# A change to a kernel

A Trainium2 kernel in raw Bass. Each change is traced through the code before it is run; then its result is given, and at the end why.

## The kernel

This version passes the check below. Parts that the changes do not touch are left out, as marked.

~~~python
import math
from contextlib import ExitStack
import concourse.bass as bass
from concourse import mybir
F32 = mybir.dt.float32
U32 = mybir.dt.uint32
ALU = mybir.AluOpType
ACT = mybir.ActivationFunctionType
AX = mybir.AxisListType
P = 128
EPS = 1e-5
BIG = 3.0e38
MASKED = -1.0e30
TOP = 2
def build(nc, x, ctx_in, fside, wqkv, head_affine, rope, wo1, bo, wq2, wk2, wv2, wo2, gate_w, gate_up_w, down_w, out):
    B, S, D = x.shape
    H = 16
    HD = D // H
    E2 = wq2.shape[1]
    HD2 = E2 // H
    T = S // P
    KD = D // P
    SLOT = 32
# ... lines 24 to 27 left out
    NE, _, F2 = gate_up_w.shape
    F = F2 // 2
    FT = F // P
    NT = B * T
    SCALE1 = 1.0 / math.sqrt(HD)
    x_v = x.rearrange("b (t p) d -> b p t d", p=P)
    c_v = ctx_in.rearrange("b (t p) d -> b p t d", p=P)
# ... lines 35 to 47 stand in the diff
            def sa(name, shape, dt=F32):
                return att.enter_context(nc.sbuf_tensor(name, shape, dt))
            w_qkv = sa("w_qkv", [P, KD, 3 * D])
            w_o1 = sa("w_o1", [P, G1, D])
            w_q2 = sa("w_q2", [P, KD, E2])
            w_k2 = sa("w_k2", [P, KD, E2])
            w_v2 = sa("w_v2", [P, KD, E2])
            w_o2 = sa("w_o2", [P, G2, D])
            w_g = sa("w_g", [P, KD, NE])
            b_o = sa("b_o", [P, D])
# ... lines 58 to 67 left out
            xn = sa("xn", [P, T, D])
            xT = sa("xT", [P, KD, S])
# ... lines 70 to 84 left out
            s_sb = sa("s_sb", [P, 3, S])
            p_sb = sa("p_sb", [P, 3, S])
            pT = sa("pT", [P, 2, T, S])
            negmax = sa("negmax", [P, H * T])
            psum_row = sa("psum_row", [P, H * T])
            pinv = sa("pinv", [P, H * T])
            logit = sa("logit", [P, T, NE])
            top = sa("top", [P, T, 8])
            topi = sa("topi", [P, T, 8], U32)
            topf = sa("topf", [P, T, 8])
# ... lines 95 to 103 stand in the diff
                    sp.dma_start(w_qkv[:], wqkv.rearrange("(k p) n -> p k n", p=P)).then_inc(loaded, 16)
                    sp.dma_start(w_k2[:], wk2.rearrange("(k p) n -> p k n", p=P)).then_inc(loaded, 16)
                    sp.dma_start(w_v2[:], wv2.rearrange("(k p) n -> p k n", p=P)).then_inc(loaded, 16)
                    sp.dma_start(w_q2[:], wq2.rearrange("(k p) n -> p k n", p=P)).then_inc(loaded, 16)
                    sp.dma_start(w_o1[:], wo1.rearrange("(g p) n -> p g n", p=P)).then_inc(loaded, 16)
                    sp.dma_start(w_o2[:], wo2.rearrange("(g p) n -> p g n", p=P)).then_inc(loaded, 16)
                    sp.dma_start(w_g[:], gate_w.rearrange("(k p) n -> p k n", p=P)).then_inc(loaded, 16)
                    sp.dma_start(b_o[:], bo.partition_broadcast(P)).then_inc(loaded, 16)
                    for i in range(2):
                        sp.dma_start(affine[:, 2 * i:2 * i + 2, :].rearrange("p a d -> p (a d)"),
                                     head_affine[2 * i:2 * i + 2, :].rearrange("a d -> (a d)").partition_broadcast(P)
                                     ).then_inc(loaded, 16)
                    for i in range(2):
                        sp.dma_start(cs[:, :, i, :], rope[i].rearrange("(t p) d -> p t d", p=P)).then_inc(loaded, 16)
                    sp.wait_ge(loaded, 16 * LOADS)
                @block.gpsimd
                def _(pool):
                    pool.memset(ident[:], 0.0).then_inc(pool_set, 1)
                    pool.memset(causal[:], 0.0).then_inc(pool_set, 1)
                    pool.memset(half_neg[:], -0.5).then_inc(pool_set, 1)
                    pool.memset(qk_pad[:], 0.0).then_inc(pool_set, 1)
# ... lines 125 to 136 stand in the diff
                    HH = HD // 2
                    n = 0
                    for i in range(2):
                        for (dst, src, rotated) in ((gcos, i, False), (gsin, i, True), (bsum, 2 + i, False),
                                                    (btmp, 2 + i, True)):
                            if not rotated:
                                nc.vector.tensor_tensor(dst[:, :, i, :], cs[:, :, 0, :],
                                                        affine[:, src:src + 1, :].to_broadcast([P, T, HD]),
                                                        ALU.mult).then_inc(tab, 1)
# ... lines 146 to 157 left out
            def layernorm(dve, pool, src, steps, pool_done, done, first_wait):
                if dve is not None:
# ... lines 160 to 165 left out
                    dve.wait_ge(steps, 2 * T)
                    nc.vector.tensor_scalar(rstd[:], mv[:, :, 1], EPS, None, ALU.add).then_inc(steps, 1)
                    dve.wait_ge(pool_done, 1)
                    for t in range(T):
                        nc.vector.tensor_scalar(xn[:, t, :], src(t), mv[:, t, 0:1], rstd[:, t:t + 1],
                                                ALU.subtract, ALU.mult).then_inc(done, 1)
# ... lines 172 to 177 stand in the diff
                        nc.semaphore("produced") as produced, nc.semaphore("evacuated") as evacuated, \
                        nc.semaphore("head_steps") as head_steps, nc.semaphore("head_root") as head_root, \
                        nc.semaphore("roped") as roped, nc.semaphore("v_copied") as v_copied, nc.Block() as block:
                    N_CT, N_K2, N_XT, N_QKV, N_V2, N_QK1 = KD, G2, KD, 2 * T, 2 * T, 2 * G1
                    AT_K2 = N_CT
                    AT_XT = AT_K2 + N_K2
# ... lines 184 to 187 left out
                    def _(sp):
                        one = bass.ds(b, 1)
                        sp.dma_start(cb[:], c_v[one].rearrange("a p t d -> p (a t) d")).then_inc(c_in, 16)
                        sp.dma_start(xb[:], x_v[one].rearrange("a p t d -> p (a t) d")).then_inc(x_in, 16)
                        sp.dma_start(mb[:], m_v[one].rearrange("a p t d -> p (a t) d")).then_inc(m_in, 16)
                        sp.wait_ge(m_in, 16)
                    @block.tensor
                    def _(pe):
# ... lines 196 to 200 left out
                        for k in range(KD):
                            for t in range(T):
                                mm = nc.tensor.transpose(bank[:, n % 8, t * P:(t + 1) * P], cb[:, t, k * P:(k + 1) * P], ident[:])
# ... lines 204 to 206 left out
                        for j in range(G2):
                            free(n)
                            for k in range(KD):
                                mm = nc.tensor.matmul(bank[:, n % 8, :], w_k2[:, k, j * P:(j + 1) * P], cT[:, k, :],
# ... lines 211 to 213 left out
                        for k in range(KD):
                            free(n)
                            for t in range(T):
                                if k == 0:
                                    pe.wait_ge(xn_ready, t + 1)
                                mm = nc.tensor.transpose(bank[:, n % 8, t * P:(t + 1) * P], xn[:, t, k * P:(k + 1) * P], ident[:])
# ... lines 220 to 273 left out
                    def _(dve):
# ... lines 275 to 277 left out
                        def step(ins):
                            nonlocal n
                            n += 1
                            ins.then_inc(head_steps, 1)
                            dve.wait_ge(head_steps, n)
                        HH = HD // 2
# ... lines 284 to 317 left out
                    def _(pool):
                        layernorm(None, pool, None, steps, root, None, None)
                        pool.wait_ge(head_steps, 4 * T + 2)
                        nc.gpsimd.tensor_tensor(hstd[:], hvar[:], half_neg[:, 0:T * 2 * H].rearrange("p (t h) -> p t h", t=T),
                                                ALU.pow).then_inc(head_root, 1)
                nc.all_engine_barrier(sems_to_clear=range(x_in.num, v_copied.num + 1))
                def attention(name, causal_mode):
# ... lines 325 to 332 left out
                    with nc.semaphore(name + "_scored") as scored, nc.semaphore(name + "_masked") as masked, \
                            nc.semaphore(name + "_exped") as exped, nc.semaphore(name + "_inverted") as inverted, \
                            nc.semaphore(name + "_normed") as normed, nc.semaphore(name + "_turned") as turned, \
                            nc.semaphore(name + "_moved_act") as moved_act, nc.semaphore(name + "_moved_dve") as moved_dve, \
                            nc.semaphore(name + "_valued") as valued, nc.semaphore(name + "_stored") as stored, nc.Block() as block:
# ... lines 338 to 355 left out
                            def turn(u):
                                pe.wait_ge(normed, u + 1)
                                if u >= 3:
                                    a, d = moves_before(u - 2)
                                    pe.wait_ge(moved_act, a) if a else None
                                    pe.wait_ge(moved_dve, d) if d else None
                                for kt in range(keys(u) // P):
                                    mm = nc.tensor.transpose(bank[:, 3 + u % 3, kt * P:(kt + 1) * P],
                                                             p_sb[:, u % 3, kt * P:(kt + 1) * P], ident[:])
                                mm.then_inc(turned, 1)
# ... lines 366 to 447 left out
                        def _(pool):
                            for u in range(U):
                                pool.wait_ge(inverted, u + 1)
                                n = keys(u)
                                nc.gpsimd.tensor_scalar(p_sb[:, u % 3, 0:n], p_sb[:, u % 3, 0:n], pinv[:, u:u + 1], 1.0,
                                                        ALU.mult, ALU.mult).then_inc(normed, 1)
                    nc.all_engine_barrier(sems_to_clear=range(scored.num, stored.num + 1))
                attention("self", True)
                with nc.semaphore("biased") as biased, nc.semaphore("projected") as projected, \
                        nc.semaphore("added") as added, nc.semaphore("m_steps") as steps, nc.semaphore("m_root") as root, \
                        nc.semaphore("m_xn_ready") as xn_ready, nc.semaphore("m_produced") as produced, \
                        nc.semaphore("m_evacuated") as evacuated, nc.Block() as block:
                    @block.gpsimd
                    def _(pool):
                        for t in range(T):
                            nc.gpsimd.tensor_tensor(xb[:, t, :], xb[:, t, :], b_o[:], ALU.add).then_inc(biased, 1)
                        layernorm(None, pool, None, steps, root, None, None)
                    @block.tensor
                    def _(pe):
                        for t in range(T):
                            for g in range(G1):
                                mm = nc.tensor.matmul(bank[:, t, 0:D], o1T[:, g, t * P:(t + 1) * P], w_o1[:, g, :],
                                                      start=(g == 0), stop=(g == G1 - 1))
                            mm.then_inc(projected, 1)
                        for k in range(KD):
                            for t in range(T):
                                if k == 0:
                                    pe.wait_ge(xn_ready, t + 1)
                                mm = nc.tensor.transpose(bank[:, 4 + k, t * P:(t + 1) * P], xn[:, t, k * P:(k + 1) * P], ident[:])
# ... lines 477 to 479 left out
                        for j in range(G2):
                            if j >= 4:
                                pe.wait_ge(evacuated, KD + j - 3)
                            for k in range(KD):
                                mm = nc.tensor.matmul(bank[:, j % 4, :], w_q2[:, k, j * P:(j + 1) * P], xT[:, k, :],
# ... lines 485 to 487 left out
                    def _(dve):
                        for t in range(T):
                            dve.wait_ge(projected, t + 1)
                            dve.wait_ge(biased, t + 1)
                            nc.vector.tensor_tensor(xb[:, t, :], bank[:, t, 0:D], xb[:, t, :], ALU.add).then_inc(added, 1)
                        layernorm(dve, None, lambda t: xb[:, t, :], steps, root, xn_ready, lambda t: dve.wait_ge(added, t + 1))
                    @block.scalar
                    def _(act):
                        for k in range(KD):
                            act.wait_ge(produced, k + 1)
                            nc.scalar.copy(xT[:, k, :], bank[:, 4 + k, :]).then_inc(evacuated, 1)
                        for j in range(G2):
                            act.wait_ge(produced, KD + j + 1)
                            nc.scalar.copy(q2T[:, j, :], bank[:, j % 4, :]).then_inc(evacuated, 1)
                nc.all_engine_barrier(sems_to_clear=range(biased.num, evacuated.num + 1))
                attention("cross", False)
                with nc.semaphore("r_projected") as projected, nc.semaphore("r_added") as added, \
# ... lines 505 to 522 stand in the diff
                            for j in range(G2):
                                mm = nc.tensor.matmul(bank[:, t, 0:D], o2T[:, j, t * P:(t + 1) * P], w_o2[:, j, :],
                                                      start=(j == 0), stop=(j == G2 - 1))
                            mm.then_inc(projected, 1)
                        for k in range(KD):
                            for t in range(T):
                                if k == 0:
                                    pe.wait_ge(xn_ready, t + 1)
                                mm = nc.tensor.transpose(bank[:, 4 + k, t * P:(t + 1) * P], xn[:, t, k * P:(k + 1) * P], ident[:])
                            mm.then_inc(produced, 1)
                        pe.wait_ge(evacuated, KD)
                        for t in range(T):
                            for k in range(KD):
# ... lines 536 to 541 stand in the diff
                            act.wait_ge(produced, k + 1)
                            nc.scalar.copy(xT[:, k, :], bank[:, 4 + k, :]).then_inc(evacuated, 1)
                        act.wait_ge(picked, 3)
                        for t in range(T):
                            nc.scalar.activation(ew[:, t, :], top[:, t, 0:TOP], ACT.Exp, bias=ntop[:, t:t + 1], scale=1.0
                                                 ).then_inc(exped, 1)
                    @block.vector
                    def _(dve):
# ... lines 550 to 554 left out
                        def step(ins):
                            nonlocal n
                            n += 1
                            ins.then_inc(picked, 1)
                            dve.wait_ge(picked, n)
                        dve.wait_ge(logits, 1)
                        step(nc.vector.tensor_copy(logit[:].rearrange("p t e -> p (t e)"), bank[:, 6, 0:T * NE]))
                        for t in range(T):
                            nc.vector.max(top[:, t, :], logit[:, t, :])
                        step(nc.vector.drain())
                        step(nc.vector.tensor_scalar(ntop[:], top[:, :, 0], -1.0, None, ALU.mult))
                        for t in range(T):
# ... lines 567 to 682 stand in the diff
    import numpy as np
    import concourse.bacc as bacc
    from concourse.bass_utils import run_bass_kernel_spmd
    x = np.asarray(x)
    B, S, D = x.shape
    HD = D // 16
    as_np = lambda a: np.ascontiguousarray(np.asarray(a))
    theta = np.arange(S)[:, None] * np.exp(-np.arange(0, HD, 2) / HD * math.log(10000.0))[None, :]
    cos, sin = np.repeat(np.cos(theta), 2, axis=1), np.repeat(np.sin(theta), 2, axis=1)
# ... lines 692 to 709 left out
~~~

## The check

Each version is built for the chip and then run in the instruction-level simulator with its race detector on. The run must end, and the outputs must be finite and agree with the reference within bounds. A version can fail by a data race, a semaphore race, a deadlock, NaN or inf, wrong values, a read of memory that it has not written, or a refusal by the build. The simulator fills memory that was never written with NaN and refuses most reads of bytes that still belong to an earlier tile.

## Change 1, to the kernel above

~~~diff
--- before.py
+++ after.py
@@ -35,13 +35,24 @@
     m_v = fside.rearrange("b o (t p) k -> b p (o t) k", p=P)
     out_b = out.rearrange("b (t p) d -> b p t d", p=P)
     out_v = out.rearrange("b (t p) d -> p (b t) d", p=P)
-    xT_dram = nc.dram_tensor("xT_dram", [B, P, KD, S], F32, kind="Internal").ap()
+    TILES = (B * S * TOP + NE * (P - 1)) // P
+    TILES += TILES % 2
+    SPARE_TILES = TILES - B * S * TOP // P
+    REGION = B * S + P
+    SPARE = NE * REGION
+    ROWS = SPARE + SPARE_TILES * P
+    xs_dram = nc.dram_tensor("xs_dram", [ROWS, D], F32, kind="Internal").ap()
+    ys_dram = nc.dram_tensor("ys_dram", [TILES * P, D], F32, kind="Internal").ap()
     with ExitStack() as ctx:
         def sb(name, shape, dt=F32):
             return ctx.enter_context(nc.sbuf_tensor(name, shape, dt))
         bank = ctx.enter_context(nc.psum_tensor("bank", [P, 8, 512], F32))
-        comb = sb("comb", [P, NT, NE])
+        share = sb("share", [P, NT, TOP])
+        choice = sb("choice", [P, TOP, NT, NE])
+        xs_row = sb("xs_row", [P, TOP, NT])
+        used = sb("used", [P, NE])
         ident = sb("ident", [P, P])
+        zeros = sb("zeros", [P, D])
         half_neg = sb("half_neg", [P, 64 * 2 * 2])
         expert_no = sb("expert_no", [P, NE])
         with ExitStack() as att:
@@ -95,9 +106,21 @@
             ntop = sa("ntop", [P, T])
             ew = sa("ew", [P, T, TOP])
             esum = sa("esum", [P, T])
-            pick = sa("pick", [P, T, NE])
+            chosen = sa("chosen", [P, TOP, T, NE])
+            either = sa("either", [P, T, NE])
+            total = sa("total", [P, T, NE])
+            rank = sa("rank", [P, T, NE])
+            picked_row = sa("picked_row", [P, TOP, T, NE])
+            slot_f = sa("slot_f", [P, TOP, T])
+            before = sa("before", [P, P])
+            ones = sa("ones", [P, P])
+            region = sa("region", [P, NE])
+            pad_f = sa("pad_f", [P, NE])
+            pad_row = sa("pad_row", [P, NE], U32)
+            lane = sa("lane", [P, 1])
+            batch_slot = sa("batch_slot", [P, TOP, T], U32)
             with nc.semaphore("loaded") as loaded, nc.semaphore("pool_set") as pool_set, \
-                    nc.semaphore("tab") as tab, nc.Block() as block:
+                    nc.semaphore("spare_zeroed") as spare_zeroed, nc.semaphore("tab") as tab, nc.Block() as block:
                 LOADS = 12
                 @block.sync
                 def _(sp):
@@ -125,12 +148,25 @@
                     pool.memset(v_pad[:], 0.0).then_inc(pool_set, 1)
                     pool.iota(expert_no[:], [[1, NE]], base=0, channel_multiplier=0,
                               allow_small_or_imprecise_dtypes=True).then_inc(pool_set, 1)
-                    pool.wait_ge(pool_set, 6)
+                    pool.iota(region[:], [[REGION, NE]], base=0, channel_multiplier=0,
+                              allow_small_or_imprecise_dtypes=True).then_inc(pool_set, 1)
+                    pool.iota(lane[:], [[0, 1]], base=0, channel_multiplier=1,
+                              allow_small_or_imprecise_dtypes=True).then_inc(pool_set, 1)
+                    pool.memset(before[:], 1.0).then_inc(pool_set, 1)
+                    pool.memset(ones[:], 1.0).then_inc(pool_set, 1)
+                    pool.memset(zeros[:], 0.0).then_inc(pool_set, 1)
+                    pool.memset(used[:], 0.0).then_inc(pool_set, 1)
+                    pool.wait_ge(pool_set, 12)
+                    pool.affine_select(out=before[:], in_=before[:], compare_op=ALU.is_gt, fill=0.0, base=0,
+                                       pattern=[[1, P]], channel_multiplier=-1).then_inc(pool_set, 1)
                     pool.affine_select(out=ident[:], in_=ident[:], compare_op=ALU.not_equal, fill=1.0, base=0,
                                        pattern=[[-1, P]], channel_multiplier=1).then_inc(pool_set, 1)
                     pool.affine_select(out=causal[:], in_=causal[:], compare_op=ALU.is_ge, fill=MASKED, base=S,
                                        pattern=[[-1, 2 * S]], channel_multiplier=1).then_inc(pool_set, 1)
-                    pool.wait_ge(pool_set, 8)
+                    pool.wait_ge(pool_set, 15)
+                    for i in range(SPARE_TILES):
+                        pool.dma_start(xs_dram[SPARE + i * P:SPARE + (i + 1) * P, :], zeros[:]).then_inc(spare_zeroed, 16)
+                    pool.wait_ge(spare_zeroed, 16 * SPARE_TILES)
                 @block.vector
                 def _(dve):
                     dve.wait_ge(loaded, 16 * LOADS)
@@ -172,6 +208,7 @@
                 else:
                     pool.wait_ge(steps, 2 * T + 1)
                     nc.gpsimd.tensor_tensor(rstd[:], rstd[:], half_neg[:, 0:T], ALU.pow).then_inc(pool_done, 1)
+            scattered = att.enter_context(nc.semaphore("scattered"))
             with nc.Fori(0, B) as b:
                 with nc.semaphore("x_in") as x_in, nc.semaphore("c_in") as c_in, nc.semaphore("m_in") as m_in, \
                         nc.semaphore("steps") as steps, nc.semaphore("root") as root, nc.semaphore("xn_ready") as xn_ready, \
@@ -505,18 +542,25 @@
                         nc.semaphore("r_steps") as steps, nc.semaphore("r_root") as root, nc.semaphore("r_xn_ready") as xn_ready, \
                         nc.semaphore("r_produced") as produced, nc.semaphore("r_evacuated") as evacuated, \
                         nc.semaphore("r_logits") as logits, nc.semaphore("r_picked") as picked, \
-                        nc.semaphore("r_exped") as exped, nc.semaphore("r_saved") as saved, nc.Block() as block:
+                        nc.semaphore("r_exped") as exped, nc.semaphore("r_chosen") as chosen_ready, \
+                        nc.semaphore("r_ranked") as ranked, nc.semaphore("r_slotted") as slotted, \
+                        nc.semaphore("r_saved") as saved, nc.Block() as block:
                     @block.sync
                     def _(sp):
                         one = bass.ds(b, 1)
                         sp.wait_ge(added, T)
                         sp.dma_start(out_b[one].rearrange("a p t d -> p (a t) d"), xb[:]).then_inc(saved, 16)
-                        sp.wait_ge(evacuated, KD)
-                        sp.dma_start(xT_dram[one].rearrange("a p k s -> p (a k) s"), xT[:]).then_inc(saved, 16)
-                        sp.wait_ge(saved, 32)
+                        sp.wait_ge(saved, 16)
                     @block.gpsimd
                     def _(pool):
                         layernorm(None, pool, None, steps, root, None, None)
+                        pool.wait_ge(slotted, 1)
+                        for t in range(T):
+                            for j in range(TOP):
+                                pool.indirect_dma_start(
+                                    out=xs_dram, out_offset=bass.IndirectOffsetOnAxis(ap=batch_slot[:, j, t:t + 1], axis=0),
+                                    in_=xn[:, t, :], in_offset=None).then_inc(scattered, 16)
+                        pool.wait_ge(scattered, 16 * T * TOP * b + 16 * T * TOP)
                     @block.tensor
                     def _(pe):
                         for t in range(T):
@@ -536,6 +580,10 @@
                                 mm = nc.tensor.matmul(bank[:, 6, t * NE:(t + 1) * NE], xT[:, k, t * P:(t + 1) * P], w_g[:, k, :],
                                                       start=(k == 0), stop=(k == KD - 1))
                         mm.then_inc(logits, 1)
+                        pe.wait_ge(chosen_ready, 1)
+                        flat = either[:].rearrange("p t e -> p (t e)")
+                        nc.tensor.matmul(bank[:, 7, 0:T * NE], before[:], flat, start=True, stop=True)
+                        nc.tensor.matmul(bank[:, 5, 0:T * NE], ones[:], flat, start=True, stop=True).then_inc(ranked, 1)
                     @block.scalar
                     def _(act):
                         for k in range(KD):
@@ -567,116 +615,280 @@
                             nc.vector.max_index(topi[:, t, :], top[:, t, :], logit[:, t, :])
                         step(nc.vector.drain())
                         step(nc.vector.tensor_copy(topf[:], topi[:]))
+                        for j in range(TOP):
+                            for t in range(T):
+                                nc.vector.tensor_scalar(chosen[:, j, t, :], expert_no[:], topf[:, t, j:j + 1], None, ALU.is_equal)
+                        step(nc.vector.drain())
+                        nc.vector.tensor_tensor(either[:], chosen[:, 0], chosen[:, 1], ALU.add).then_inc(chosen_ready, 1)
                         dve.wait_ge(exped, T)
                         step(nc.vector.tensor_tensor(esum[:], ew[:, :, 0], ew[:, :, 1], ALU.add))
                         step(nc.vector.reciprocal(esum[:], esum[:]))
-                        step(nc.vector.tensor_tensor(ew[:], ew[:], esum[:, :, None].to_broadcast([P, T, TOP]), ALU.mult))
-                        for t in range(T):
-                            step(nc.vector.tensor_scalar(pick[:, t, :], expert_no[:], topf[:, t, 0:1], ew[:, t, 0:1],
-                                                         ALU.is_equal, ALU.mult))
-                            step(nc.vector.tensor_scalar(logit[:, t, :], expert_no[:], topf[:, t, 1:2], ew[:, t, 1:2],
-                                                         ALU.is_equal, ALU.mult))
-                        step(nc.vector.tensor_tensor(comb[:, bass.ds(b * T, T), :], pick[:], logit[:], ALU.add))
+                        nc.vector.tensor_tensor(share[:, bass.ds(b * T, T), :], ew[:], esum[:, :, None].to_broadcast([P, T, TOP]),
+                                                ALU.mult)
+                        dve.wait_ge(ranked, 1)
+                        step(nc.vector.tensor_copy(total[:].rearrange("p t e -> p (t e)"), bank[:, 5, 0:T * NE]))
+                        for t in range(T):
+                            step(nc.vector.tensor_tensor(rank[:, t, :], used[:], region[:], ALU.add))
+                            step(nc.vector.tensor_tensor(used[:], used[:], total[:, t, :], ALU.add))
+                        step(nc.vector.tensor_tensor(rank[:].rearrange("p t e -> p (t e)"), bank[:, 7, 0:T * NE],
+                                                     rank[:].rearrange("p t e -> p (t e)"), ALU.add))
+                        for j in range(TOP):
+                            step(nc.vector.tensor_tensor(picked_row[:, j], chosen[:, j], rank[:], ALU.mult))
+                            step(nc.vector.tensor_reduce(slot_f[:, j, :], picked_row[:, j], AX.X, ALU.add))
+                        nc.vector.tensor_copy(batch_slot[:], slot_f[:]).then_inc(slotted, 1)
+                        nc.vector.tensor_copy(xs_row[:, :, bass.ds(b * T, T)], slot_f[:])
+                        for j in range(TOP):
+                            nc.vector.tensor_copy(choice[:, j, bass.ds(b * T, T), :], chosen[:, j])
                 nc.all_engine_barrier(sems_to_clear=range(projected.num, saved.num + 1))
+            with nc.semaphore("pad_steps") as pad_steps, nc.semaphore("pad_ready") as pad_ready, \
+                    nc.semaphore("padded") as padded, nc.Block() as block:
+                @block.vector
+                def _(dve):
+                    nc.vector.tensor_tensor(pad_f[:], used[:], region[:], ALU.add).then_inc(pad_steps, 1)
+                    dve.wait_ge(pad_steps, 1)
+                    nc.vector.tensor_scalar(pad_f[:], pad_f[:], lane[:], None, ALU.add).then_inc(pad_steps, 1)
+                    dve.wait_ge(pad_steps, 2)
+                    nc.vector.tensor_copy(pad_row[:], pad_f[:]).then_inc(pad_ready, 1)
+                @block.gpsimd
+                def _(pool):
+                    pool.wait_ge(pad_ready, 1)
+                    for e in range(NE):
+                        pool.indirect_dma_start(
+                            out=xs_dram, out_offset=bass.IndirectOffsetOnAxis(ap=pad_row[:, e:e + 1], axis=0),
+                            in_=zeros[:], in_offset=None).then_inc(padded, 16)
+                    pool.wait_ge(padded, 16 * NE)
         with ExitStack() as moe:
             def sm(name, shape, dt=F32):
                 return moe.enter_context(nc.sbuf_tensor(name, shape, dt))
             x_all = sm("x_all", [P, NT, D])
-            xT_all = sm("xT_all", [P, KD, B * S])
-            with nc.semaphore("back") as back, nc.Block() as block:
+            w_gu = sm("w_gu", [P, NE * KD, F2])
+            w_dn = sm("w_dn", [P, NE * FT, D])
+            tiles_f = sm("tiles_f", [P, NE])
+            tiles_i = sm("tiles_i", [P, NE], U32)
+            ends = sm("ends", [P, NE])
+            tile_no = sm("tile_no", [P, TILES])
+            past = sm("past", [P, TILES, NE])
+            skipped = sm("skipped", [P, TILES, NE])
+            t_expert = sm("t_expert", [P, TILES])
+            t_start = sm("t_start", [P, TILES])
+            t_row = sm("t_row", [P, TILES])
+            expert_of = sm("expert_of", [P, TILES], U32)
+            row_of = sm("row_of", [P, TILES], U32)
+            shift = sm("shift", [P, NE])
+            shifted = sm("shifted", [P, NT, NE])
+            ys_row_f = sm("ys_row_f", [P, TOP, NT])
+            ys_row = sm("ys_row", [P, TOP, NT], U32)
+            xs = sm("xs", [P, 2, D])
+            xsT = sm("xsT", [P, 2, KD * P])
+            sil = sm("sil", [P, 2, F])
+            hid = sm("hid", [P, 2, F])
+            hidT = sm("hidT", [P, 2, F])
+            ys = sm("ys", [P, 2, D])
+            with ExitStack() as sems:
+                def sem(name):
+                    return sems.enter_context(nc.semaphore(name))
+                w_in, map_steps, map_ready, no_set = sem("w_in"), sem("map_steps"), sem("map_ready"), sem("no_set")
+                loaded = [sem("loaded0"), sem("loaded1")]
+                stored = [sem("stored0"), sem("stored1")]
+                turned, xsT_ready, gated, upped = sem("e_turned"), sem("xsT_ready"), sem("gated"), sem("upped")
+                silued, hidden, h_turned, hidT_ready = sem("silued"), sem("hidden"), sem("h_turned"), sem("hidT_ready")
+                downed, ys_ready = sem("downed"), sem("ys_ready")
+                block = sems.enter_context(nc.Block())
+                XT_BANK, GATE_BANK, UP_BANK, HT_BANK, DOWN_BANK = 0, 1, 3, 5, 6
+                PAIRS = TILES // 2
                 @block.sync
                 def _(sp):
-                    sp.dma_start(x_all[:], out_v).then_inc(back, 16)
+                    sp.dma_start(w_gu[:], gate_up_w.rearrange("e (k p) f -> p (e k) f", p=P)).then_inc(w_in, 16)
+                    sp.dma_start(w_dn[:], down_w.rearrange("e (k p) f -> p (e k) f", p=P)).then_inc(w_in, 16)
+                    sp.dma_start(x_all[:], out_v).then_inc(w_in, 16)
+                    for q in range(2):
+                        sp.sem_inc(stored[q], 16)
+                    with sp.Fori(0, PAIRS) as it:
+                        for q in range(2):
+                            sp.wait_ge(ys_ready, 2 * it + q + 3)
+                            sp.dma_start(ys_dram[bass.ds((2 * it + q) * P, P), :], ys[:, q, :]).then_inc(stored[q], 16)
+                    for q in range(2):
+                        sp.wait_ge(stored[q], 16 * (PAIRS + 1))
+                @block.gpsimd
+                def _(pool):
+                    pool.iota(tile_no[:], [[1, TILES]], base=0, channel_multiplier=0,
+                              allow_small_or_imprecise_dtypes=True).then_inc(no_set, 1)
+                    pool.wait_ge(map_ready, 1)
+                    def load(i, q):
+                        row = pool.value_load(row_of[0:1, bass.ds(i, 1)], min_val=0, max_val=ROWS - P)
+                        pool.dma_start(xs[:, q, :], xs_dram[bass.ds(row, P), :]).then_inc(loaded[q], 16)
+                    load(0, 0)
+                    load(1, 1)
+                    with pool.Fori(0, PAIRS - 1) as it:
+                        for q in range(2):
+                            pool.wait_ge(turned, 2 * it + q + 1)
+                            load(2 * it + q + 2, q)
+                @block.tensor
+                def _(pe):
+                    def turn(i, q):
+                        pe.wait_ge(loaded[q], 16 * i)
+                        for k in range(KD):
+                            mm = nc.tensor.transpose(bank[:, XT_BANK, k * P:(k + 1) * P], xs[:, q, k * P:(k + 1) * P], ident[:])
+                        mm.then_inc(turned, 1)
+                    def expert(i):
+                        return pe.value_load(expert_of[0:1, bass.ds(i, 1)], min_val=0, max_val=NE - 1)
+                    def widen(q, e, first_bank, column, done):
+                        for k in range(KD):
+                            mm = nc.tensor.matmul(bank[:, first_bank + q, :], xsT[:, q, k * P:(k + 1) * P],
+                                                  w_gu[:, bass.ds(e * KD + k, 1), column:column + F].rearrange("p a f -> p (a f)"),
+                                                  start=(k == 0), stop=(k == KD - 1))
+                        mm.then_inc(done, 1)
+                    def turn_hidden(i, q):
+                        pe.wait_ge(hidden, i + 2)
+                        for f in range(FT):
+                            mm = nc.tensor.transpose(bank[:, HT_BANK, f * P:(f + 1) * P], hid[:, q, f * P:(f + 1) * P], ident[:])
+                        mm.then_inc(h_turned, 1)
+                    def down(i, q, e):
+                        pe.wait_ge(hidT_ready, i + 1)
+                        pe.wait_ge(ys_ready, i + 1)
+                        for f in range(FT):
+                            mm = nc.tensor.matmul(bank[:, DOWN_BANK + q, 0:D], hidT[:, q, f * P:(f + 1) * P],
+                                                  w_dn[:, bass.ds(e * FT + f, 1), :].rearrange("p a d -> p (a d)"),
+                                                  start=(f == 0), stop=(f == FT - 1))
+                        mm.then_inc(downed, 1)
+                    pe.wait_ge(map_ready, 1)
+                    turn(1, 0)
+                    pe.wait_ge(xsT_ready, 1)
+                    pe.wait_ge(w_in, 48)
+                    e = expert(0)
+                    widen(0, e, GATE_BANK, 0, gated)
+                    turn(1, 1)
+                    widen(0, e, UP_BANK, F, upped)
+                    def tile_step(it, j, last=False):
+                        i = 2 * it + j
+                        q, r = j, 1 - j
+                        e, e_next = expert(i), expert(i + 1)
+                        pe.wait_ge(xsT_ready, i + 2)
+                        widen(r, e_next, GATE_BANK, 0, gated)
+                        turn_hidden(i, q)
+                        if not last:
+                            turn(it + 2, q)
+                        widen(r, e_next, UP_BANK, F, upped)
+                        down(i, q, e)
+                    with pe.Fori(0, PAIRS - 1) as it:
+                        tile_step(it, 0)
+                        tile_step(it, 1)
+                    tile_step(PAIRS - 1, 0, last=True)
+                    turn_hidden(TILES - 1, 1)
+                    down(TILES - 1, 1, expert(TILES - 1))
+                @block.scalar
+                def _(act):
+                    def move_x(i, q):
+                        act.wait_ge(turned, i + 1)
+                        nc.scalar.copy(xsT[:, q, :], bank[:, XT_BANK, 0:KD * P]).then_inc(xsT_ready, 1)
+                    def silu(i, q):
+                        act.wait_ge(gated, i + 1)
+                        act.wait_ge(hidden, i)
+                        nc.scalar.activation(sil[:, q, :], bank[:, GATE_BANK + q, :], ACT.Silu).then_inc(silued, 1)
+                    def move_y(it, j):
+                        act.wait_ge(downed, 2 * it + j + 1)
+                        act.wait_ge(stored[j], 16 * it + 16)
+                        nc.scalar.copy(ys[:, j, :], bank[:, DOWN_BANK + j, 0:D]).then_inc(ys_ready, 1)
+                    act.sem_inc(ys_ready, 2)
+                    move_x(0, 0)
+                    act.wait_ge(gated, 1)
+                    nc.scalar.activation(sil[:, 0, :], bank[:, GATE_BANK, :], ACT.Silu).then_inc(silued, 1)
+                    move_x(1, 1)
+                    with act.Fori(0, PAIRS - 1) as it:
+                        for j in range(2):
+                            silu(2 * it + j + 1, 1 - j)
+                            move_x(2 * it + j + 2, j)
+                            move_y(it, j)
+                    silu(TILES - 1, 1)
+                    move_y(PAIRS - 1, 0)
+                    move_y(PAIRS - 1, 1)
+                @block.vector
+                def _(dve):
+                    n = 0
+                    def step(ins):
+                        nonlocal n
+                        n += 1
+                        ins.then_inc(map_steps, 1)
+                        dve.wait_ge(map_steps, n)
+                    LOG_P = P.bit_length() - 1
+                    step(nc.vector.tensor_scalar(tiles_f[:], used[:], float(P - 1), None, ALU.add))
+                    step(nc.vector.tensor_copy(tiles_i[:], tiles_f[:]))
+                    step(nc.vector.tensor_scalar(tiles_i[:], tiles_i[:], LOG_P, None, ALU.logical_shift_right))
+                    step(nc.vector.tensor_copy(tiles_f[:], tiles_i[:]))
+                    step(nc.vector.tensor_copy(ends[:], tiles_f[:]))
+                    for e in range(1, NE):
+                        step(nc.vector.tensor_tensor(ends[:, e:e + 1], ends[:, e:e + 1], ends[:, e - 1:e], ALU.add))
+                    dve.wait_ge(no_set, 1)
+                    shape = [P, TILES, NE]
+                    step(nc.vector.tensor_tensor(past[:], tile_no[:, :, None].to_broadcast(shape), ends[:, None, :].to_broadcast(shape),
+                                                 ALU.is_ge))
+                    step(nc.vector.tensor_reduce(t_expert[:], past[:], AX.X, ALU.add))
+                    step(nc.vector.tensor_tensor(skipped[:], past[:], tiles_f[:, None, :].to_broadcast(shape), ALU.mult))
+                    step(nc.vector.tensor_reduce(t_start[:], skipped[:], AX.X, ALU.add))
+                    step(nc.vector.tensor_tensor(t_row[:], tile_no[:], t_start[:], ALU.subtract))
+                    step(nc.vector.tensor_scalar(t_row[:], t_row[:], float(P), None, ALU.mult))
+                    step(nc.vector.scalar_tensor_tensor(t_row[:], t_expert[:], float(REGION), t_row[:], ALU.mult, ALU.add))
+                    step(nc.vector.tensor_scalar(t_expert[:], t_expert[:], float(NE - 1), None, ALU.min))
+                    step(nc.vector.tensor_copy(expert_of[:], t_expert[:]))
+                    step(nc.vector.tensor_copy(row_of[:], t_row[:]))
+                    dve.sem_inc(map_ready, 1)
+                    dve.sem_inc(hidden, 1)
+                    def multiply(i, q):
+                        dve.wait_ge(silued, i + 1)
+                        dve.wait_ge(upped, i + 1)
+                        nc.vector.tensor_tensor(hid[:, q, :], bank[:, UP_BANK + q, :], sil[:, q, :], ALU.mult).then_inc(hidden, 1)
+                    def move_hidden(i, q):
+                        dve.wait_ge(h_turned, i + 1)
+                        nc.vector.tensor_copy(hidT[:, q, :], bank[:, HT_BANK, :]).then_inc(hidT_ready, 1)
+                    multiply(0, 0)
+                    with dve.Fori(0, PAIRS - 1) as it:
+                        for j in range(2):
+                            move_hidden(2 * it + j, j)
+                            multiply(2 * it + j + 1, 1 - j)
+                    move_hidden(TILES - 2, 0)
+                    multiply(TILES - 1, 1)
+                    move_hidden(TILES - 1, 1)
+                    step(nc.vector.tensor_tensor(shift[:], ends[:], tiles_f[:], ALU.subtract))
+                    step(nc.vector.tensor_scalar(shift[:], shift[:], float(P), None, ALU.mult))
+                    step(nc.vector.scalar_tensor_tensor(shift[:], expert_no[:], -float(REGION), shift[:], ALU.mult, ALU.add))
+                    for j in range(TOP):
+                        step(nc.vector.tensor_tensor(shifted[:], choice[:, j], shift[:, None, :].to_broadcast([P, NT, NE]), ALU.mult))
+                        step(nc.vector.tensor_reduce(ys_row_f[:, j, :], shifted[:], AX.X, ALU.add))
+                        step(nc.vector.tensor_tensor(ys_row_f[:, j, :], ys_row_f[:, j, :], xs_row[:, j, :], ALU.add))
+                    nc.vector.tensor_copy(ys_row[:], ys_row_f[:])
+            nc.all_engine_barrier()
+            RING = 4
+            yg = sm("yg", [P, RING, TOP, D])
+            with ExitStack() as sems:
+                def sem(name):
+                    return sems.enter_context(nc.semaphore(name))
+                gathered = [sem(f"gathered{i}") for i in range(RING)]
+                combined, out_done = sem("combined"), sem("out_done")
+                block = sems.enter_context(nc.Block())
+                @block.gpsimd
+                def _(pool):
+                    for t in range(NT):
+                        if t >= RING:
+                            pool.wait_ge(combined, TOP * (t - RING + 1))
+                        for j in range(TOP):
+                            pool.indirect_dma_start(
+                                out=yg[:, t % RING, j, :], out_offset=None, in_=ys_dram,
+                                in_offset=bass.IndirectOffsetOnAxis(ap=ys_row[:, j, t:t + 1], axis=0)).then_inc(gathered[t % RING], 16)
+                @block.vector
+                def _(dve):
+                    for t in range(NT):
+                        dve.wait_ge(gathered[t % RING], 16 * TOP * (t // RING + 1))
+                        for j in range(TOP):
+                            if j:
+                                dve.wait_ge(combined, TOP * t + j)
+                            nc.vector.scalar_tensor_tensor(x_all[:, t, :], yg[:, t % RING, j, :], share[:, t, j:j + 1],
+                                                           x_all[:, t, :], ALU.mult, ALU.add).then_inc(combined, 1)
+                @block.sync
+                def _(sp):
                     for b in range(B):
-                        sp.dma_start(xT_all[:, :, b * S:(b + 1) * S], xT_dram[b]).then_inc(back, 16)
-                    sp.wait_ge(back, 16 * (B + 1))
-            nc.all_engine_barrier()
-            w_gu = sm("w_gu", [P, 2, KD, F2])
-            w_dn = sm("w_dn", [P, 2, FT, D])
-            sil = sm("sil", [P, 2, S])
-            hid = sm("hid", [P, 2, FT, S])
-            gu_v = gate_up_w.rearrange("e (k p) f -> e p k f", p=P)
-            dn_v = down_w.rearrange("e (k p) f -> e p k f", p=P)
-            PAIR = 2
-            NU = PAIR * B * FT
-            ND = PAIR * B * T
-            with nc.Fori(0, NE // PAIR) as pair:
-                with nc.semaphore("w_in0") as w_in0, nc.semaphore("w_in1") as w_in1, nc.semaphore("gated") as gated, \
-                        nc.semaphore("silued") as silued, nc.semaphore("hidden") as hidden, nc.semaphore("downed") as downed, \
-                        nc.semaphore("summed") as summed, nc.Block() as block:
-                    w_in = [w_in0, w_in1]
-                    @block.sync
-                    def _(sp):
-                        for i in range(PAIR):
-                            one = bass.ds(pair * PAIR + i, 1)
-                            sp.dma_start(w_gu[:, i], gu_v[one].rearrange("a p k f -> p (a k) f")).then_inc(w_in[i], 16)
-                            sp.dma_start(w_dn[:, i], dn_v[one].rearrange("a p k f -> p (a k) f")).then_inc(w_in[i], 16)
-                    @block.tensor
-                    def _(pe):
-                        def up(u):
-                            i, c, f = u // (B * FT), u // FT % B, u % FT
-                            if c == 0 and f == 0:
-                                pe.wait_ge(w_in[i], 32)
-                            if u >= 2:
-                                pe.wait_ge(hidden, u - 1)
-                            for part in range(2):
-                                for k in range(KD):
-                                    mm = nc.tensor.matmul(bank[:, 2 * (u % 2) + part, :],
-                                                          w_gu[:, i, k, part * F + f * P:part * F + (f + 1) * P],
-                                                          xT_all[:, k, c * S:(c + 1) * S], start=(k == 0), stop=(k == KD - 1))
-                            mm.then_inc(gated, 1)
-                        def down(chunk):
-                            i = chunk // B
-                            pe.wait_ge(hidden, (chunk + 1) * FT)
-                            for t in range(T):
-                                d = chunk * T + t
-                                if d >= 4:
-                                    pe.wait_ge(summed, d - 3)
-                                for f in range(FT):
-                                    mm = nc.tensor.matmul(bank[:, 4 + d % 4, 0:D], hid[:, chunk % 2, f, t * P:(t + 1) * P],
-                                                          w_dn[:, i, f, :], start=(f == 0), stop=(f == FT - 1))
-                                mm.then_inc(downed, 1)
-                        for u in range(NU + 1):
-                            if u < NU:
-                                up(u)
-                            if u >= FT and u % FT == 0:
-                                down(u // FT - 1)
-                    @block.scalar
-                    def _(act):
-                        for u in range(NU):
-                            act.wait_ge(gated, u + 1)
-                            if u >= 2:
-                                act.wait_ge(hidden, u - 1)
-                            nc.scalar.activation(sil[:, u % 2, :], bank[:, 2 * (u % 2), :], ACT.Silu).then_inc(silued, 1)
-                    @block.vector
-                    def _(dve):
-                        def multiply(u):
-                            chunk = u // FT
-                            dve.wait_ge(silued, u + 1)
-                            if chunk >= 2:
-                                dve.wait_ge(downed, (chunk - 1) * T)
-                            nc.vector.tensor_tensor(hid[:, chunk % 2, u % FT, :], bank[:, 2 * (u % 2) + 1, :], sil[:, u % 2, :],
-                                                    ALU.mult).then_inc(hidden, 1)
-                        def add(d):
-                            i, tile = divmod(d, NT)
-                            dve.wait_ge(downed, d + 1)
-                            if i == 1 and tile == 0:
-                                dve.wait_ge(summed, NT)
-                            nc.vector.scalar_tensor_tensor(
-                                x_all[:, tile, :], bank[:, 4 + d % 4, 0:D], comb[:, tile, bass.ds(pair * PAIR + i, 1)],
-                                x_all[:, tile, :], ALU.mult, ALU.add).then_inc(summed, 1)
-                        for u in range(NU + 2):
-                            if u < NU:
-                                multiply(u)
-                            if u >= FT + 1 and (u - 1) % FT == 0:
-                                for t in range(T):
-                                    add(((u - 1) // FT - 1) * T + t)
-                nc.all_engine_barrier(sems_to_clear=range(w_in0.num, summed.num + 1))
-        with nc.semaphore("out_done") as out_done, nc.Block() as block:
-            @block.sync
-            def _(sp):
-                sp.dma_start(out_v, x_all[:]).then_inc(out_done, 16)
-                sp.wait_ge(out_done, 16)
+                        sp.wait_ge(combined, TOP * T * (b + 1))
+                        sp.dma_start(out_v[:, b * T:(b + 1) * T, :], x_all[:, b * T:(b + 1) * T, :]).then_inc(out_done, 16)
+                    sp.wait_ge(out_done, 16 * B)
 def kernel(x, ctx_1024, fside_Bx1xSxS2_0, L0_attn_Wq, L0_attn_Wk, L0_attn_Wv, L0_attn_q_gamma, L0_attn_q_beta,
            L0_attn_k_gamma, L0_attn_k_beta, L0_attn_Wo, L0_attn_bo, L0_xattn_Wq, L0_xattn_Wk, L0_xattn_Wv, L0_xattn_Wo,
            L0_ffn_gate_w, L0_ffn_gate_up_w, L0_ffn_down_w):
~~~

### Trace

**1. The diff, hunk by hunk.**
- DRAM: `xT_dram` goes; `xs_dram [ROWS, D]` and `ys_dram [TILES*P, D]` come. New SBUF: `share`, `choice`, `xs_row`, `used`, `zeros`.
- Attention scope: `pick` goes; `chosen`, `either`, `total`, `rank`, `picked_row`, `slot_f`, `before`, `ones`, `region`, `pad_*`, `lane`, `batch_slot` come.
- Set-up: six more Pool fills, `pool_set` 12 then 15, spare tiles zeroed on `spare_zeroed`.
- `scattered` is allocated outside the batch loop.
- Router: `xT` store removed, two count matmuls in banks 7 and 5, row computation, indirect scatter of `xn`.
- Pad block: zero rows after each expert's rows.
- Expert phase: a tile map, then a five-engine pipeline on banks 0 to 7.
- Final phase: gather through a ring of 4, combine, store per batch.

**2. Set-up counts.** The old code waited for 6 fills, then 8. Six are added: `region`, `lane`, `before`, `ones`, `zeros`, `used`, giving 12; three `affine_select` instructions give 15. The spare DMAs read `zeros` after 15, and Pool waits `16 * SPARE_TILES`. `before` keeps 1 where m - p > 0, so the matmul gives out[m] = count of p < m, an exclusive prefix.

**3. Banks 7 and 5 in the router.** Might bank 5 still hold a transpose? PE has passed `pe.wait_ge(evacuated, KD)` before the logits, so ScalarE has read every bank 4+k. `either` is complete by `chosen_ready`, and the `chosen` writes by `step(nc.vector.drain())`. `ranked` sits on the second matmul; the Trainium skill's tensor engine page says matmuls complete in program order, so it covers both. VectorE reads one PSUM operand per instruction.

**4. Row numbers.** For t=0, `rank` = used + region, and `used` grows by `total` under a `step`; for t=1 it starts after tile 0's tokens. The bank 7 prefix is then added. An expert receives at most B*S tokens, and REGION = B*S + P, so rows plus 128 pad rows stay in the region. The values are small integers in fp32. The indices of one DMA are distinct.

**5. The scatter.** `xn` rows were written before the logits that `slotted` depends on. Pool waits `16 * T * TOP * b + 16 * T * TOP`: 16·T·TOP on trip 0, twice that on trip 1. Is `scattered` cleared midway? It is allocated before `x_in`, outside the printed clear range `x_in.num` to `v_copied.num`. The full total is awaited before the barrier, so the next batch cannot overwrite `xn` early. The scatters' destination rows do not overlap.

**6. Writes without an increment.** `share`, `xs_row`, `choice` and later `ys_row` have none. `share`, `xs_row` and `choice` are followed by `nc.all_engine_barrier`, and `ys_row` by another before Pool reads it. The kept code leaves its last `o1T` copy to the block's end and that barrier alone before PE reads it, so together they do carry completion.

**7. Tile map.** Sum of ceil(c/128) is at most (B*S*TOP + NE*127)/128, which `TILES` covers, rounded to even. A tile past the last expert has `t_expert` = NE, giving SPARE + (i - total)*128; total is at least B*S*TOP/P, so the index stays below `SPARE_TILES`. Zeroed rows are there. Every row loaded was scattered, padded or zeroed, so no NaN enters. `expert_of` is clamped to NE-1. `shift` maps e*REGION + r to start*128 + r, matching `ys_dram`.

**8. Pipeline, first trips.** Pre-increments: `ys_ready` 2, `hidden` 1, `stored` 16 each. PE turns tile 0, waits `xsT_ready` 1, gates tile 0, turns tile 1, ups tile 0. Step i=0: waits `xsT_ready` 2, gates tile 1 in bank 2, waits `hidden` 2 (`multiply(0)`), turns hidden, turns tile 2 on `loaded[0]` 32, ups, then `down(0)` on `hidT_ready` 1 and `ys_ready` 1. ScalarE runs `silu(1)`, `move_x(2)`, `move_y(0)`; VectorE runs `move_hidden(0)`, `multiply(1)`. Step i=1 needs `xsT_ready` 3, from `move_x(2)`, which needs nothing later. No cycle appears.

**9. Pipeline, reuse at general i.**
- Bank 0: tile i+2 is turned after `xsT_ready` i+2, so tile i+1 was read.
- Gate and up banks of tile i+1 held tile i-1; `turn_hidden(i-1)` waited for `hidden` i+1, which is `multiply(i-1)`, itself behind `silu(i-1)`.
- Bank 5: `down(i-1)` waited for `hidT_ready` i.
- Banks 6 and 7: `down(i)` waits `ys_ready` i+1, which is `move_y(i-2)`.
- `xsT[q]`: `move_x(i+2)` waits for a turn issued after tile i's up matmuls, complete in order.
- `hidT[q]`: `move_hidden(i)` follows `turn_hidden(i)`, behind `down(i-2)`.
- `sil`: `silu(i+1)` waits `hidden` i+1, `multiply(i-1)`.
- `xs[q]`: a reload waits `turned` 2it+q+1.
- `ys[q]`: `stored` 16it+16 is 16 from the pre-increment, then 32 from the first store; that store comes after `move_y(0)`, so another increment cannot meet the earlier wait.

**10. Last trips.** The loop ends at i = TILES-3, having turned tile TILES-1. The tail covers TILES-2 and TILES-1 on all of PE, ScalarE and VectorE. SyncE awaits `16 * (PAIRS + 1)`: pre-increment plus PAIRS stores. Pool's loads end at TILES-1.

**11. Pad block to expert phase.** There is no explicit barrier between them, yet `w_gu` may land where `pad_row` was. Does SyncE run ahead? That rests on what leaving `nc.Block()` does. The printed lines do not show it, and the Trainium skill does not say. Pool itself awaits `padded` before its own loads. The point stays open.

**12. Final phase.** Ring slot t%4 waits `gathered` 32·(t//4+1), the total of both gathers; refill waits `combined` 2(t-3). The second addition waits `combined` 2t+1. SyncE waits for 2T(b+1). All match.

**13. Space and operands.** Weights for every expert are now resident, and NE is not printed, so no total can be formed. Scatters and gathers are on Pool; no DMA touches PSUM; each product has one PSUM input.

**14. Weighing.** No certain fault was found. The riskiest new access is the sharing of bank 0, closed by `pe.wait_ge(xsT_ready, i + 2)`. The remaining risk is step 11's block exit, which would be a data race, with space behind it. The forecast is a pass.

Verdict before the run: it passes the check (chance of passing: 68 in 100).

### Result

The version passed the check.

## Why change 1 passed

A near version failed with a semaphore race:

~~~text
SemaphoreRace: Pool (I-3899) drains, which waits for semaphore $158 r_scattered to reach 256, the software DGE's count for the DMAs it queued on it, but the semaphore is at 128 after being decremented or cleared without a dma_reset: on hardware Pool is still waiting (dma_reset the semaphore before clearing it).
~~~

From that version to this one (the hunks that bear on the fault; 9 others are left out):

~~~diff
--- before.py
+++ after.py
@@ -205,4 +209,5 @@
                     pool.wait_ge(steps, 2 * T + 1)
                     nc.gpsimd.tensor_tensor(rstd[:], rstd[:], half_neg[:, 0:T], ALU.pow).then_inc(pool_done, 1)
+            scattered = att.enter_context(nc.semaphore("scattered"))
             with nc.Fori(0, B) as b:
                 with nc.semaphore("x_in") as x_in, nc.semaphore("c_in") as c_in, nc.semaphore("m_in") as m_in, \
@@ -540,5 +545,5 @@
                         nc.semaphore("r_exped") as exped, nc.semaphore("r_chosen") as chosen_ready, \
                         nc.semaphore("r_ranked") as ranked, nc.semaphore("r_slotted") as slotted, \
-                        nc.semaphore("r_saved") as saved, nc.semaphore("r_scattered") as scattered, nc.Block() as block:
+                        nc.semaphore("r_saved") as saved, nc.Block() as block:
                     @block.sync
                     def _(sp):
@@ -556,5 +561,5 @@
                                     out=xs_dram, out_offset=bass.IndirectOffsetOnAxis(ap=batch_slot[:, j, t:t + 1], axis=0),
                                     in_=xn[:, t, :], in_offset=None).then_inc(scattered, 16)
-                        pool.wait_ge(scattered, 16 * T * TOP)
+                        pool.wait_ge(scattered, 16 * T * TOP * b + 16 * T * TOP)
                     @block.tensor
                     def _(pe):
@@ -632,6 +637,8 @@
                             step(nc.vector.tensor_reduce(slot_f[:, j, :], picked_row[:, j], AX.X, ALU.add))
                         nc.vector.tensor_copy(batch_slot[:], slot_f[:]).then_inc(slotted, 1)
-                        nc.vector.tensor_copy(slot[:, bass.ds(b * T, T), :], slot_f[:].rearrange("p j t -> p t j"))
-                nc.all_engine_barrier(sems_to_clear=range(projected.num, scattered.num + 1))
+                        nc.vector.tensor_copy(xs_row[:, :, bass.ds(b * T, T)], slot_f[:])
+                        for j in range(TOP):
+                            nc.vector.tensor_copy(choice[:, j, bass.ds(b * T, T), :], chosen[:, j])
+                nc.all_engine_barrier(sems_to_clear=range(projected.num, saved.num + 1))
             with nc.semaphore("pad_steps") as pad_steps, nc.semaphore("pad_ready") as pad_ready, \
                     nc.semaphore("padded") as padded, nc.Block() as block:
~~~

The easiest break is the scatter's completion semaphore inside `nc.Fori(0, B)`. Each batch queues T*TOP indirect DMAs from Pool, each adding 16 to `scattered`.

The near version allocated it as `r_scattered` beside the router's semaphores. It ended each batch with `sems_to_clear=range(projected.num, scattered.num + 1)` and waited for only `16 * T * TOP`. The message gives the rule: the software DGE keeps its own running count of what it queued on a semaphore, and Pool's drain waits for that count. A clear without a `dma_reset` lowers the semaphore but not the count. One batch adds 128, so 256 is two batches' worth; the semaphore at 128 means that the first batch's 128 was cleared. The drain is likely the second batch's.

Here `scattered = att.enter_context(nc.semaphore("scattered"))` stands before the loop, the router's clear ends at `saved.num + 1`, and the wait is cumulative: `16 * T * TOP * b + 16 * T * TOP`, so 128 and then 256. Semaphore and count stay equal. The sync-queue semaphores such as `saved` are still cleared every batch, and this version passes.

The rule comes from the message. The message says that on hardware Pool would still be waiting; that was not run.

The trace in hindsight. The forecast was right. Step 5 decided it: `scattered` lies outside the loop's clears, with targets of 128 on trip 0 and 256 on trip 1. It reached the right lines but not the reason, the software DGE's running count. It also tested only the range `x_in.num` to `v_copied.num`; the range that mattered is `range(projected.num, saved.num + 1)`. Step 14 named bank 0 as the riskiest access instead. Step 6 rested partly on how the kept code uses its barrier. The pass settles step 11's open block exit and step 13's unformed space total for this build and simulator, nothing about the chip.

To carry over. When Pool DMAs are queued inside a loop, check that no barrier in the loop clears their semaphore without a `dma_reset`, and, where it is not cleared, that the wait grows with the trip number.
